# A change to a kernel

A Trainium2 kernel in raw Bass. Each change is traced through the code before it is run; then its result is given, and at the end why.

## The inputs

The reference program's inputs, by name, type and shape:

~~~text
x: float32 [64, 64, 512]
itok_B_0_7: int32 [64]
L0_cond_Wg: float32 [512, 2048]
L0_cond_Wu: float32 [512, 2048]
L0_cond_Wd: float32 [2048, 512]
L0_cond_Ag: float32 [8, 512, 16]
L0_cond_Bg: float32 [8, 16, 2048]
L0_cond_Au: float32 [8, 512, 16]
L0_cond_Bu: float32 [8, 16, 2048]
L0_cond_Ad: float32 [8, 2048, 16]
L0_cond_Bd: float32 [8, 16, 512]
L1_cond_weights: float32 [8, 64, 64]
~~~

## The kernel

This version passes the check below. Parts that the changes do not touch are left out, as marked.

~~~python
from contextlib import ExitStack
import concourse.bass as bass
from concourse import mybir
F32 = mybir.dt.float32
F32R = mybir.dt.float32r
I32 = mybir.dt.int32
ALU = mybir.AluOpType
ACT = mybir.ActivationFunctionType
P = 128
BATCH, SEQ, D, I = 64, 64, 512, 2048
ADAPTERS, RANK = 8, 16
CH = I // P
KT = D // P
GROUPS, GT, HALF = 4, 1024, 512
STEPS = GROUPS * CH
SLOTS = GT // SEQ
QUADS, QS = 4, 4
# ... lines 18 to 25 left out
PAIRS, KC = 16, CH // 2
PPG = PAIRS // GROUPS
HD = D // 2
TR = 2 * RANK
WHI, AHI, WLO, ALO = 0, HD, HD + TR, 2 * HD + TR
# ... lines 31 to 33 left out
XOPS = (B11, T1, T2, B21, T3, B22, NT4)
X_ORDER = [(B11, B21, T1, T2, T3, B22, NT4)] + [XOPS] * (GROUPS - 1)
PRODUCTS = 7
H11, HS1, H22, HS2, H12, HS3, HS4 = range(PRODUCTS)
WD11, WDT1, WDN4, WDT2, WD21, WDT3, WD22 = range(PRODUCTS)
WD_ORDER = (WDT1, WD11, WDN4, WDT2, WD21, WDT3, WD22)
AD_SLOTS = (WD11, WDT1, WDN4, WD21)
AD_SLOT_AFTER = (1, 2, 3, 5)
KIB4 = 4096
def cond_resid_kernel(nc, x, xg, idx, packed, wd, a_gu, b_gu, a_d, b_d, w1, slot_mask, tok_mask, eye, out):
    ctx = ExitStack()
    with ctx:
        def sem(name):
            return ctx.enter_context(nc.semaphore(name))
        slab = ctx.enter_context(nc.sbuf_tensor("slab", [P, 53208], F32))
        base = nc.sbuf_base - 53208 * 4
        def at(name, offset, shape, dt=F32):
            return nc.alloc_sbuf_tensor_at(name, shape, dt, offset=base + offset)
# ... lines 52 to 62 left out
        h_f = [at(f"h_f{i}", 139264 + i * KIB4, [P, GT]) for i in range(2)]
# ... lines 64 to 72 left out
        hs1, hs2, hs3 = [at(f"hs{i + 1}", 204800 + i * 2048, [P, HALF]) for i in range(3)]
# ... lines 74 to 78 left out
        smask = at("smask", 211200, [P, QS])
# ... lines 80 to 82 left out
        wd_homes = {WD11: [("11", 0, KC, WIDE)], WDT1: [("t1a", 18432, 6, WIDE), ("t1b", 200192, 2, WIDE)],
                    WDN4: [("n4", 90112, KC, WIDE)], WDT2: [("t2", 32768, KC, SLIM)], WD21: [("21", 49152, KC, WIDE)],
                    WDT3: [("t3", 67584, KC, SLIM)], WD22: [("22a", 83968, 3, SLIM), ("22b", 112640, 5, SLIM)]}
# ... lines 86 to 101 stand in the diff
        td_m = at("td_m", 197120, [P, 2, TR])
        td_hl = at("td_hl", 197376, [P, 2, 2, 3, RANK], F32R)
        td_t = at("td_t", 198144, [P, 2, P], F32R)
        ad_diff = at("ad_diff", 199168, [P, KC, TR])
        ps = [ctx.enter_context(nc.psum_tensor(f"ps{i}", [P, 2 * D], F32)) for i in range(4)]
        RA = [ps[0][:, 0:D], ps[2][:, 0:D]]
        RB = [ps[0][:, D:2 * D], ps[2][:, D:2 * D]]
        RC = [ps[1][:, 0:D], ps[3][:, 0:D]]
        RD = ps[3][:, D:2 * D]
        RT = ps[1][:, D:2 * D]
# ... lines 112 to 123 left out
        h_stored = [sem(f"h_stored{i}") for i in range(PRODUCTS)]
        hs1_done, hs2_done, hs3_done, hs4_done = sem("hs1_done"), sem("hs2_done"), sem("hs3_done"), sem("hs4_done")
# ... lines 126 to 128 left out
        w_added, w_hi_done, w_lo_done = sem("w_added"), sem("w_hi_done"), sem("w_lo_done")
# ... lines 130 to 132 left out
        p1_done, p2_done, p3_done, p4_done = sem("p1_done"), sem("p2_done"), sem("p3_done"), sem("p4_done")
        p5_done, p6_done, p7_done, l22_done = sem("p5_done"), sem("p6_done"), sem("p7_done"), sem("l22_done")
        p1_kept, p5_kept, u2_kept = sem("p1_kept"), sem("p5_kept"), sem("u2_kept")
        c11_done, u3_done, v22_done, c12_done = sem("c11_done"), sem("u3_done"), sem("v22_done"), sem("c12_done")
        silu1_done, silu2_done = sem("silu1_done"), sem("silu2_done")
        h1_done, h2_done = sem("h1_done"), sem("h2_done")
        tab_in, tab_hi_done, tab_lo_done, tab_stored = sem("tab_in"), sem("tab_hi_done"), sem("tab_lo_done"), sem("tab_stored")
        wd_in = [sem(f"wd_in{i}") for i in range(PRODUCTS)]
        wd12_in, wdy_in, wd21_early = sem("wd12_in"), sem("wdy_in"), sem("wd21_early")
        t1_done, t3_done, t2_done, n4_done = sem("t1_done"), sem("t3_done"), sem("t2_done"), sem("n4_done")
        wdt3_stored, wdn4_stored = sem("wdt3_stored"), sem("wdn4_stored")
# ... lines 144 to 150 stand in the diff
        mix_zero, mix_clear = sem("mix_zero"), sem("mix_clear")
        mix_in = [sem(f"mix_in{i}") for i in range(2)]
        product_done = sem("product_done")
# ... lines 154 to 186 left out
        def load_no(s):
            return s - PIECE * (s // CH)
        block = ctx.enter_context(nc.Block())
        @block.sync
        def _(sp):
            def load_w(s):
                n = load_no(s)
                if n >= 2:
                    sp.wait_ge(w_lo_done, 3 * (n - 2) + 1)
# ... lines 196 to 201 left out
            def store_op(s, op, tile, col):
                g, k = s // CH, chunk_of(s) // 2
                sp.dma_start(h_dram[PPG * g:PPG * (g + 1), op, :, k, :].rearrange("q p t -> p q t"),
                             tile[:, col:col + HALF].rearrange("p (q t) -> p q t", q=PPG)).then_inc(h_stored[op], 16)
            def store_even(s):
                sp.wait_ge(h1_done, s + 1)
                store_op(s, H11, h_f[0], 0)
            def store_odd(s):
                sp.wait_ge(h2_done, s + 1)
                store_op(s, H22, h_f[1], HALF)
                sp.wait_ge(h1_done, s + 1)
                store_op(s, H12, h_f[1], 0)
            def store_s3(n):
                sp.wait_ge(hs3_done, n + 1)
                store_op(2 * n, HS3, hs3, 0)
            def store_s12(n):
                sp.wait_ge(hs1_done, n + 1)
                store_op(2 * n, HS1, hs1, 0)
                sp.wait_ge(hs2_done, n + 1)
# ... lines 221 to 227 stand in the diff
                for half in range(2):
                    r = half * QR + (b % QS) * RANK
                    sp.dma_start(bq_raw[r:r + RANK, b // QS, :, :],
                                 b_gu[0, bass.ds(slot_numbers[b], 1)].rearrange("a r k c -> (a r) k c"))\
                        .then_inc(bq_raw_in[2 * b // SLOTS], 16)
            def gather_b(n, first, last):
# ... lines 234 to 238 left out
                if n >= 2:
                    sp.wait_ge(p4_done, 2 * n - 2)
# ... lines 241 to 246 left out
            def load_parts(op, a, source):
                k = 0
                for w in wd_raw[op]:
                    n = w.shape[1]
                    sp.dma_start(w[:, :, a:a + HD], source[:, k:k + n, :]).then_inc(wd_in[op], 16)
                    k += n
            def load_wd11():
                sp.wait_ge(x_lo_done, 7 * GROUPS)
                load_parts(WD11, WLO, wd[0])
            def load_wd12():
                sp.wait_ge(x_lo_done, 7 * GROUPS)
                sp.wait_ge(t_lo_done, 2 * QUADS * GROUPS)
                for w, k in zip(wd_raw[WDT1], (0, 6)):
                    sp.dma_start(w[:, :, 0:HD], wd[1, :, k:k + w.shape[1], :]).then_inc(wd12_in, 16)
            def load_wd22_early():
                sp.wait_ge(p4_done, STEPS - CH)
                sp.dma_start(wd_y[:, :, :], wd[3]).then_inc(wdy_in, 16)
            def load_wd21_early():
                sp.wait_ge(x_lo_done, 7 * GROUPS)
                sp.dma_start(wd_raw[WD11][0][:, :, 0:HD], wd[2]).then_inc(wd21_early, 16)
            def store_t3():
                sp.wait_ge(t3_done, 4)
                k = 0
                for w in wd_raw[WDT1]:
                    n = w.shape[1]
                    sp.dma_start(wd_dram[0, :, k:k + n, :], w[:, :, 0:HD]).then_inc(wdt3_stored, 16)
                    k += n
            def store_n4():
                sp.wait_ge(n4_done, 4)
                sp.dma_start(wd_dram[1], wd_raw[WD11][0][:, :, 0:HD]).then_inc(wdn4_stored, 16)
            def load_n4():
                sp.wait_ge(wdn4_stored, 16)
                sp.wait_ge(w_lo_done, 3 * (load_no(STEPS - 1) + 1))
                sp.wait_ge(p4_done, STEPS - 1)
                load_parts(WDN4, WLO, wd_dram[1])
            def load_wd21():
                sp.wait_ge(p7_done, STEPS)
                load_parts(WD21, WLO, wd[2])
            def load_wdt3():
                sp.wait_ge(wdt3_stored, 32)
                sp.wait_ge(p4_done, STEPS)
                load_parts(WDT3, HD, wd_dram[0])
            def load_wd22():
                sp.wait_ge(p4_done, STEPS)
                load_parts(WD22, HD, wd[3])
            def load_h(n):
# ... lines 293 to 298 stand in the diff
                    sp.wait_ge(h_lo_done, n - 3)
                sp.wait_ge(h_stored[i], 16 * KC * (p // PPG + 1))
# ... lines 301 to 322 stand in the diff
                    a = number(sp, seq_of(p, b))
                    r = (b % 2) * 3 * RANK
                    sp.dma_start(bd_m[p % 2][r:r + 3 * RANK, b // 2, :].bitcast(F32),
                                 bd_dram[bass.ds(a, 1)].rearrange("a e r d -> (a e r) d")).then_inc(bd_in[p % 2], 16)
# ... lines 327 to 332 left out
                gather_raw(b)
            load_w(2)
            gather_b(1, 0, SLOTS)
# ... lines 336 to 351 stand in the diff
                if s == STEPS - CH + 1:
                    load_wd11()
                    load_wd12()
# ... lines 355 to 359 left out
                    store_t3()
                if s == STEPS - CH + 11:
# ... lines 362 to 370 stand in the diff
            load_wdt3()
            store_odd(STEPS - 1)
# ... lines 373 to 387 stand in the diff
                if i == 5 and p + 2 < PAIRS:
                    load_ad(p + 2)
            p = PAIRS - 1
            for j in (1, 0):
                sp.wait_ge(y_done[j], p + 1)
                sp.dma_start(out[p, :, j], xs[p % 3][:, j, :]).then_inc(y_last_stored, 16)
            sp.wait_ge(y_last_stored, 32)
        @block.gpsimd
        def _(pool):
# ... lines 397 to 415 left out
            def bq0_lo(pair):
                q = slice(2 * pair, 2 * pair + 2)
                pool.wait_ge(bq0_hi_done, pair + 1)
                pool.tensor_tensor(bq[0][:, q, :, WB:2 * WB], bq_raw[:, q, :, :], bq[0][:, q, :, 0:WB].bitcast(F32),
                                   ALU.subtract).then_inc(bq0_lo_done, 1)
            def load_tables():
                pool.wait_ge(p4_done, 2 * CH)
                pool.dma_start(tab_bd[:, :], b_d).then_inc(tab_in, 16)
                pool.dma_start(tab_w1[:, :], w1).then_inc(tab_in, 16)
            def store_tables():
# ... lines 426 to 432 left out
                pool.dma_start(bd_dram[:, 2], tab_bd[:, :]).then_inc(tab_stored, 16)
                pool.dma_start(w1_dram[1].rearrange("a c d -> (a c d)").rearrange("(p f) -> p f", p=P),
# ... lines 435 to 448 stand in the diff
            def make_zeros():
                pool.wait_ge(h_stored[HS3], 16 * STEPS // 2)
                pool.memset(zeros[:, :, :], 0.0).then_inc(mix_zero, 1)
            def load_mix(p):
                if p < 2:
                    pool.wait_ge(mix_clear, 2 * p + 2)
                if p >= 2:
                    for j in range(2):
                        pool.wait_ge(mixed[j], p - 1)
                for b in range(QS):
                    a = number(pool, seq_of(p, b))
                    r = SEQ * (b % 2)
                    for part, tile in enumerate((mix_hi, mix_lo)):
                        pool.dma_start(tile[p % 2][r:r + SEQ, b // 2, r:r + SEQ].bitcast(F32),
                                       w1_dram[part, bass.ds(a, 1)].rearrange("a c d -> (a c) d")).then_inc(mix_in[p % 2], 16)
            def store_y(p):
                for j in range(2):
                    pool.wait_ge(y_done[j], p + 1)
                    pool.dma_start(out[p, :, j], xs[p % 3][:, j, :]).then_inc(y_stored[p % 3], 16)
# ... lines 468 to 470 left out
            pool.tensor_tensor(xst[T3][:, :], xst[B22][:, :], xst[B12][:, :], ALU.subtract).then_inc(t3_first, 1)
# ... lines 472 to 485 left out
            for g in range(1, GROUPS - 1):
                for q in range(QUADS):
                    gather_a(g, q)
            gather_a(GROUPS - 1, 0)
            load_tables()
            store_tables()
            for q in range(1, QUADS):
# ... lines 493 to 504 stand in the diff
        @block.scalar
        def _(act):
# ... lines 507 to 513 left out
            def hi(dst, src):
                return act.activation(dst, src, ACT.Copy)
            def x_hi(g, k):
                src = XOPS[k]
                if src < 4:
                    act.wait_ge(x_in[src], 16 * (g + 1))
                elif g == 0 and src == T3:
                    act.wait_ge(t3_first, 1)
                else:
                    act.wait_ge(x_added[src], g if src == T3 else g + 1)
# ... lines 524 to 526 left out
                hi(xo_hi[k][:, :], xst[src][:, :]).then_inc(x_hi_done, 1)
            def w_hi_raw(s):
                act.wait_ge(w_in[s % 2], 16 * (load_no(s) // 2 + 1))
                if s >= 2:
                    act.wait_ge(p4_done, s - 1)
                hi(w_hi[s % 2][:, 0:3 * WB], raw[s % 2][:, 0:3 * WB]).then_inc(w_hi_done, 1)
            def w_hi_sum(s, half):
                act.wait_ge(w_added, 4 * load_no(s) + 3 + half)
# ... lines 535 to 555 left out
            def keep_p1(s):
                act.wait_ge(p1_done, s + 1)
                if s:
                    act.wait_ge(h1_done, s)
                act.activation(p1_s[:, :], RA[s % 2], ACT.Copy).then_inc(p1_kept, 1)
            def keep_p5(s):
                act.wait_ge(p5_done, s + 1)
                if s:
                    act.wait_ge(u3_done, s)
                act.activation(p5_s[:, :], RC[s % 2], ACT.Copy).then_inc(p5_kept, 1)
            def keep_u2(s):
                act.wait_ge(p6_done, s + 1)
                if s:
                    act.wait_ge(h2_done, s)
                act.activation(u2_s[:, :], RA[s % 2], ACT.Copy).then_inc(u2_kept, 1)
# ... lines 571 to 580 left out
            def wd_hi(op):
                lo_at = WLO if op in AD_SLOTS else HD
                if op == WDT1:
                    act.wait_ge(t1_done, 4)
                    act.wait_ge(wdt3_stored, 32)
                elif op == WDT2:
                    act.wait_ge(t2_done, 4)
                    act.wait_ge(p5_done, STEPS)
                else:
                    act.wait_ge(wd_in[op], 16 * len(wd_raw[op]))
                if op == WD11:
                    act.wait_ge(wdn4_stored, 16)
                for w, r in zip(wd_hl[op], wd_raw[op]):
                    m = hi(w[:, :, 0:HD], wd_y[:, :, :] if op == WDT2 else r[:, :, lo_at:lo_at + HD])
                m.then_inc(wd_hi_done, 1)
            def h_hi(n):
                act.wait_ge(h_in[n % 4], 16 * (n // 4 + 1))
                if n == 0:
                    act.wait_ge(p4_done, STEPS - 2)
                if n == 1:
                    act.wait_ge(p4_done, STEPS)
                if n >= 3:
                    act.wait_ge(product_done, n - 2)
                hi(hh[n % 3][:, :, :], h_raw[n % 4][:, :, :]).then_inc(h_hi_done, 1)
# ... lines 605 to 611 stand in the diff
                    act.wait_ge(product_done, PRODUCTS * (p - 1) + op + 1)
                if op == WDN4:
                    act.wait_ge(ad_diff_done, p + 1)
                j, e = (0, 1, 1, 0)[part], (0, 0, 1, 1)[part]
                k = 0
                for w in wd_hl[op]:
                    n = w.shape[1]
# ... lines 619 to 625 stand in the diff
            def td_hi(p, j):
                act.wait_ge(td_masked[j], p + 1)
                if p:
                    act.wait_ge(td_turned[j], p)
                src = td_m[:, j, :].rearrange("p (s r) -> p s r", s=2)
                hi(td_hl[:, j, :, 0, :], src)
                hi(td_hl[:, j, :, 2, :], src).then_inc(td_hi_done[j], 1)
            def td_turn(p, j):
# ... lines 634 to 637 left out
                        act.wait_ge(product_done, PRODUCTS * p)
                ra, rb, rc, rd = banks(p)
# ... lines 640 to 648 stand in the diff
            def x1_split_hi(p, j):
                if j == 0:
# ... lines 651 to 657 left out
                if p == 0:
                    act.wait_ge(wd_lo_done, WD_ORDER.index(WDT2) + 1)
                hi(x1_hi[:, j, :], xs[p % 3][:, j, :]).then_inc(x1_hi_done[j], 1)
# ... lines 661 to 689 left out
            for s in range(1, STEPS - 1):
                g, c = divmod(s, CH)
                first, last = c == 0 and g > 0, c == CH - 1 and g + 1 < GROUPS
# ... lines 693 to 719 left out
                if last:
                    x_hi(g + 1, 4)
                    x_hi(g + 1, 5)
                if s == STEPS - 5:
                    wd_hi(WDT1)
                if s == STEPS - 3:
                    wd_hi(WD11)
                silu_2(s)
            s = STEPS - 1
# ... lines 729 to 740 stand in the diff
                p, i = divmod(n, PRODUCTS)
                more = p + 1 < PAIRS
# ... lines 743 to 752 left out
                if n == 1:
                    wd_hi(WD21)
                    ad_hi(0, 3)
                if n == 3:
# ... lines 757 to 763 stand in the diff
                if i == 3:
                    td_turn(p, 1)
                if i == 5:
                    td_turn(p, 0)
                if i in AD_SLOT_AFTER and more:
                    ad_hi(p + 1, AD_SLOT_AFTER.index(i))
            p = PAIRS - 1
            for j in (1, 0):
                x1_split_hi(p, j)
        @block.vector
        def _(dve):
            def lo(dst, src, hi):
                return dve.tensor_tensor(dst, src, hi.bitcast(F32), ALU.subtract)
            def x_add(g, k, half):
                dst, a, b, op = ((T3, B22, B12, ALU.subtract), (T1, B12, B11, ALU.subtract),
                                 (T2, B22, T1, ALU.subtract), (NT4, B21, T2, ALU.subtract))[k]
                for src in (a, b):
                    if src < 4:
                        dve.wait_ge(x_in[src], 16 * (g + 1))
                    else:
                        dve.wait_ge(x_added[src], g + 1)
                cols = slice(0, BLK) if half is None else slice(half * HALF, (half + 1) * HALF)
                m = dve.tensor_tensor(xst[dst][:, cols], xst[a][:, cols], xst[b][:, cols], op)
                if half != 0:
                    m.then_inc(x_added[dst], 1)
            def x_lo(g, k):
                dve.wait_ge(x_hi_done, x_turn(g, k) + 1)
                lo(xo_lo[k][:, :], xst[XOPS[k]][:, :], xo_hi[k][:, :]).then_inc(x_lo_done, 1)
            def w_add(s, k):
# ... lines 793 to 801 left out
                if k == 1:
                    dve.tensor_tensor(w[2], c[0], c[3], ALU.subtract).then_inc(w_added, 1)
                if k == 2:
                    dve.wait_ge(w_added, 4 * n + 1)
                    dve.tensor_tensor(w[1], w[0], c[0], ALU.subtract).then_inc(w_added, 1)
                if k == 3:
                    dve.wait_ge(w_added, 4 * n + 3)
                    dve.tensor_tensor(w[3], c[1], w[1], ALU.subtract).then_inc(w_added, 1)
            def w_lo_raw(s):
                dve.wait_ge(w_hi_done, 3 * load_no(s) + 1)
                lo(w_lo[s % 2][:, 0:3 * WB], raw[s % 2][:, 0:3 * WB], w_hi[s % 2][:, 0:3 * WB]).then_inc(w_lo_done, 1)
            def w_lo_sum(s, half):
                dve.wait_ge(w_hi_done, 3 * load_no(s) + 2 + half)
                a, b = half * 2 * WB, 3 * WB + half * 2 * WB
                lo(w_lo[s % 2][:, b:b + 2 * WB], wsum[:, a:a + 2 * WB], w_hi[s % 2][:, b:b + 2 * WB])\
                    .then_inc(w_lo_done, 1)
            def t_mask(g, q):
# ... lines 819 to 823 left out
                dve.tensor_tensor(t_f[:, :].rearrange("p (b t) -> p b t", t=SEQ),
                                  bank[:, 0:QT].rearrange("p (b t) -> p b t", t=SEQ),
                                  smask[:, :].unsqueeze(2).to_broadcast([P, QS, SEQ]), ALU.mult).then_inc(t_masked, 1)
            def t_lo(g, q):
# ... lines 828 to 831 left out
                lo(gate[QR:P, cols], t_f[0:QR, :], gate[0:QR, cols]).then_inc(t_lo_done, 1)
                dve.wait_ge(t_hi_done, 2 * i + 2)
                lo(up[0:QR, cols], t_f[QR:P, :], up[QR:P, cols]).then_inc(t_lo_done, 1)
# ... lines 835 to 838 left out
            def make_u3(s):
                dve.wait_ge(p7_done, s + 1)
                dve.wait_ge(p5_kept, s + 1)
                if s:
                    dve.wait_ge(h2_done, s)
                dve.tensor_tensor(v22[:, :], RA[s % 2], p5_s[:, :], ALU.add).then_inc(u3_done, 1)
            def make_c22(s):
                dve.wait_ge(l22_done, s + 1)
                dve.wait_ge(u3_done, s + 1)
                dve.tensor_tensor(v22[:, :], RD, v22[:, :], ALU.add).then_inc(v22_done, 1)
            def make_c12(s):
                dve.wait_ge(p3_done, s + 1)
                dve.wait_ge(u2_kept, s + 1)
                dve.tensor_tensor(u2_s[:, :], RC[s % 2], u2_s[:, :], ALU.add).then_inc(c12_done, 1)
            def make_h2(s):
                if s < 2:
# ... lines 855 to 866 stand in the diff
            def make_s3(n):
                dve.wait_ge(h1_done, 2 * n + 1)
                dve.wait_ge(h2_done, 2 * n + 1)
                if n:
                    dve.wait_ge(h_stored[HS3], 16 * n)
                dve.tensor_tensor(hs3[:, :], h_f[0][:, 0:HALF], h_f[0][:, HALF:GT], ALU.subtract).then_inc(hs3_done, 1)
            def make_s1(n):
                dve.wait_ge(h2_done, 2 * n + 2)
                if n:
                    dve.wait_ge(h_stored[HS1], 16 * n)
                dve.tensor_tensor(hs1[:, :], h_f[0][:, HALF:GT], h_f[1][:, HALF:GT], ALU.add).then_inc(hs1_done, 1)
# ... lines 878 to 889 stand in the diff
                dve.tensor_tensor(tab_w1[:, :], tab_w1[:, :], tab_w1_hi[:, :].bitcast(F32), ALU.subtract).then_inc(tab_lo_done, 1)
            def quarter(op, m, a):
                w, k = (wd_raw[op][0], 2 * m) if op == WD11 or m < 3 else (wd_raw[op][1], 0)
                return w[:, k:k + 2, a:a + HD]
            def wd_t1(m):
                dve.wait_ge(wd12_in, 32)
                dve.wait_ge(wd_in[WD11], 16)
                out_t1 = wd_raw[WDT1][m // 3][:, 2 * m % 6:2 * m % 6 + 2, WLO:WLO + HD]
                dve.tensor_tensor(out_t1, quarter(WDT1, m, 0), quarter(WD11, m, WLO), ALU.subtract).then_inc(t1_done, 1)
            def wd_t3(m):
# ... lines 900 to 902 left out
                dve.tensor_tensor(out_t3, wd_y[:, 2 * m:2 * m + 2, :], quarter(WDT1, m, 0), ALU.subtract).then_inc(t3_done, 1)
            def wd_t2(m):
# ... lines 905 to 907 left out
                dve.tensor_tensor(y, y, quarter(WDT1, m, WLO), ALU.subtract).then_inc(t2_done, 1)
            def wd_n4(m):
                dve.wait_ge(wd21_early, 16)
                dve.wait_ge(t2_done, m + 1)
                dve.tensor_tensor(quarter(WD11, m, 0), quarter(WD11, m, 0), wd_y[:, 2 * m:2 * m + 2, :], ALU.subtract)\
                    .then_inc(n4_done, 1)
            def wd_lo(op):
                dve.wait_ge(wd_hi_done, WD_ORDER.index(op) + 1)
                a = WLO if op in AD_SLOTS else HD
# ... lines 917 to 930 stand in the diff
                op = AD_SLOTS[part]
                dve.wait_ge(ad_hi_done, 4 * p + part + 1)
                j, e = (0, 1, 1, 0)[part], (0, 0, 1, 1)[part]
                k = 0
                for w in wd_hl[op]:
                    n = w.shape[1]
# ... lines 937 to 943 stand in the diff
                m.then_inc(ad_lo_done, 1)
            def td_first(p, j):
                dve.wait_ge(product_done, PRODUCTS * p + (H11, HS1)[j] + 1)
                ra, rb, rc, rd = banks(p)
                dve.tensor_tensor(td_b[:, j, :], (ra, rc)[j][:, HD:HD + TR], tmask[:, :], ALU.mult).then_inc(td_kept[j], 1)
            def td_add(p, j):
                dve.wait_ge(td_kept[j], p + 1)
                dve.wait_ge(product_done, PRODUCTS * p + (H12, H22)[j] + 1)
                ra, rb, rc, rd = banks(p)
                dve.tensor_tensor(td_f[:, j, :], (rb, rd)[j][:, HD:HD + TR], td_b[:, j, :], ALU.add).then_inc(td_sum[j], 1)
# ... lines 954 to 964 left out
            def add_p1(p):
                dve.wait_ge(product_done, PRODUCTS * p + H11 + 1)
                dve.wait_ge(res_in[p % 3], 16 * (p // 3 + 1))
                dst = part_of(p, 0, 0)
                dve.tensor_tensor(dst, banks(p)[0][:, 0:HD], dst, ALU.add).then_inc(p1_added, 1)
            def add_p5(p):
                dve.wait_ge(product_done, PRODUCTS * p + HS1 + 1)
                dst = part_of(p, 1, 1)
                dve.tensor_tensor(dst, banks(p)[2][:, 0:HD], dst, ALU.add).then_inc(p5_added, 1)
            def add_u2(p):
                dve.wait_ge(product_done, PRODUCTS * p + HS2 + 1)
                dst = part_of(p, 0, 1)
                dve.tensor_tensor(dst, banks(p)[0][:, 0:HD], dst, ALU.add).then_inc(u2_added, 1)
            def add_p4(p):
                dve.wait_ge(lora_21_done, p + 1)
                dst = part_of(p, 1, 0)
                dve.tensor_tensor(dst, banks(p)[3][:, 0:HD], dst, ALU.add).then_inc(p4_added, 1)
            def add_u3(p):
                dve.wait_ge(product_done, PRODUCTS * p + HS3 + 1)
                dve.wait_ge(p4_added, p + 1)
                dst = part_of(p, 1, 0)
                dve.tensor_tensor(dst, banks(p)[0][:, 0:HD], dst, ALU.add).then_inc(u3_added, 1)
# ... lines 987 to 1001 left out
            def x1_split_lo(p, j):
                dve.wait_ge(x1_hi_done[j], p + 1)
                lo(x1_lo[:, j, :], xs[p % 3][:, j, :], x1_hi[:, j, :]).then_inc(x1_lo_done[j], 1)
            def make_y(p, j):
                dve.wait_ge(mixed[j], p + 1)
                ra, rb, rc, rd = banks(p)
                dve.tensor_tensor(xs[p % 3][:, j, :], (rb, rd)[j], xs[p % 3][:, j, :], ALU.add).then_inc(y_done[j], 1)
# ... lines 1009 to 1041 left out
            make_c22(0)
            make_c12(0)
            for s in range(1, STEPS - 1):
                g, c = divmod(s, CH)
                first, last = c == 0 and g > 0, c == CH - 1 and g + 1 < GROUPS
                more = fresh(s + 1)
# ... lines 1048 to 1066 stand in the diff
                if last:
                    for k in range(3):
                        x_lo(g + 1, k)
                late = LATE_T if g == 0 else 0
                if 5 <= c - late < 9 and g + 1 < GROUPS:
                    t_mask(g + 1, c - late - 5)
                if 8 <= c < 15 and g + 1 < GROUPS and c != 11:
                    k = c - 8 if c < 11 else c - 9
                    x_add(g + 1, k // 2 if c < 14 else 2, k % 2)
                make_c11(s)
                if 5 <= c - late < 9 and g + 1 < GROUPS:
# ... lines 1078 to 1083 stand in the diff
                        if s < STEPS - CH + 5:
                            wd_t1(k)
                        elif s < STEPS - CH + 7:
                            wd_t3(k)
                        elif s < STEPS - CH + 9:
# ... lines 1089 to 1107 stand in the diff
            make_s3(s // 2)
            make_s4(s // 2 - 1)
            h_lo(0)
            make_ad_diff(0)
            wd_lo(WDN4)
# ... lines 1113 to 1115 left out
            make_u3(s)
# ... lines 1117 to 1122 left out
            for n in range(PAIRS * PRODUCTS):
# ... lines 1124 to 1139 left out
                if i == 4:
                    add_u2(p)
                if i == 5:
                    td_add(p, 0)
                    td_mask(p, 0)
                    td_lo(p, 0)
                    add_p4(p)
                if i == 6:
                    add_u3(p)
                if n == 0:
                    h_lo(1)
                if n + 2 < PAIRS * PRODUCTS:
                    h_lo(n + 2)
# ... lines 1153 to 1166 stand in the diff
                if i == 2 and p:
                    make_y(p - 1, 0)
                if i == 3 and p:
# ... lines 1170 to 1172 left out
                if i in AD_SLOT_AFTER and more:
                    ad_lo(p + 1, AD_SLOT_AFTER.index(i))
# ... lines 1175 to 1184 left out
        def _(pe):
# ... lines 1186 to 1206 left out
            def lora_a(g, q):
                i = g * QUADS + q
                pe.wait_ge(a_gathered, QS * (i + 1))
# ... lines 1210 to 1217 left out
                for k in range(KT):
                    src = xst[(B11, B12, B21, B22)[2 * (k // 2) + q // 2]][:, (k % 2) * HALF:(k % 2 + 1) * HALF]
# ... lines 1220 to 1332 left out
            def lora_down(p, j, half, bank):
                pe.wait_ge(td_t_done[j], p + 1)
                pe.wait_ge(bd_in[p % 2], 16 * QS * (p // 2 + 1))
                return pe.matmul(bank[:, 0:HD], td_t[0:3 * TR, j, :], bd_m[p % 2][0:3 * TR, j, half * HD:(half + 1) * HD],
                                 start=False, stop=True, skip_group_check=True)
            def mix_tile(p, j):
                pe.wait_ge(mix_in[p % 2], 16 * 2 * QS * (p // 2 + 1))
# ... lines 1340 to 1344 left out
                pe.matmul(bank, mix_hi[p % 2][:, j, :], x1_lo[:, j, :], start=False, stop=True).then_inc(mixed[j], 1)
# ... lines 1346 to 1348 left out
            for n in range(PAIRS * PRODUCTS):
                p, i = divmod(n, PRODUCTS)
                ra, rb, rc, rd = banks(p)
                if n == 0:
                    pe.wait_ge(h1_done, STEPS - 1)
                    pe.wait_ge(c11_done, STEPS - 1)
                    pe.wait_ge(c12_done, STEPS - 1)
                if n == PRODUCTS:
                    pe.wait_ge(h1_done, STEPS)
# ... lines 1358 to 1364 left out
                if p == 0:
                    pe.wait_ge(wd_lo_done, WD_ORDER.index(i) + 1)
                if i in AD_SLOTS:
                    pe.wait_ge(ad_lo_done, 4 * p + AD_SLOTS.index(i) + 1)
                if i == HS2:
                    pe.wait_ge(p1_added, p + 1)
                if i == HS3:
                    pe.wait_ge(u2_added, p + 1)
                if i == HS4:
                    pe.wait_ge(p5_added, p + 1)
                for k in range(KC):
# ... lines 1376 to 1395 stand in the diff
                mix_tile(PAIRS - 1, j)
def kernel(x, itok_B_0_7, L0_cond_Wg, L0_cond_Wu, L0_cond_Wd, L0_cond_Ag, L0_cond_Bg, L0_cond_Au,
           L0_cond_Bu, L0_cond_Ad, L0_cond_Bd, L1_cond_weights):
# ... lines 1399 to 1402 left out
    xf = np.asarray(x).reshape(BATCH * SEQ, D)
# ... lines 1404 to 1437 left out
~~~

## The check

Each version is built for the chip and then run in the instruction-level simulator with its race detector on. The run must end, and the outputs must be finite and agree with the reference within bounds. A version can fail by a data race, a semaphore race, a deadlock, NaN or inf, wrong values, a read of memory that it has not written, or a refusal by the build. The simulator fills memory that was never written with NaN and refuses most reads of bytes that still belong to an earlier tile.

## Change 1, to the kernel above

~~~diff
--- before.py
+++ after.py
@@ -86,16 +86,16 @@
         wd_hl = {op: [at(f"wd_{m}", o, [P, n, w], F32R) for m, o, n, w in v] for op, v in wd_homes.items()}
         wd_raw = {op: [at(f"wd_raw_{m}", o, [P, n, w]) for m, o, n, w in v] for op, v in wd_homes.items()}
         wd_y = at("wd_y", 180224, [P, KC, HD])
-        h_raw = [at(f"h_raw{i}", o, [P, KC, P]) for i, o in enumerate((147456, 151552, 122880, 126976))]
+        h_raw = [at(f"h_raw{i}", o, [P, KC, P]) for i, o in enumerate((147456, 108544, 122880, 126976))]
         hh = [at(f"hh{i}", 155648 + i * 8192, [P, KC, P], F32R) for i in range(3)]
         hl = [at(f"hl{i}", 155648 + i * 8192 + KIB4, [P, KC, P], F32R) for i in range(3)]
-        xs = [at(f"xs{i}", 135168 + i * KIB4, [P, 2, D]) for i in range(3)]
+        xs = [at(f"xs{i}", o, [P, 2, D]) for i, o in enumerate((188416, 139264, 143360))]
         x1_hi = at("x1_hi", 180224, [P, 2, D], F32R)
         x1_lo = at("x1_lo", 184320, [P, 2, D], F32R)
-        bd_m = [at(f"bd_m{i}", 188416 + i * KIB4, [P, 2, D], F32R) for i in range(2)]
-        ad_raw = [at(f"ad_raw{i}", o, [P, QS, 2, KC, RANK]) for i, o in enumerate((108544, 131072))]
-        mix_hi = [at(f"mix_hi{i}", 204800 + i * 2048, [P, 2, P], F32R) for i in range(2)]
-        mix_lo = [at(f"mix_lo{i}", 205824 + i * 2048, [P, 2, P], F32R) for i in range(2)]
+        bd_m = [at(f"bd_m{i}", o, [P, 2, D], F32R) for i, o in enumerate((192512, 135168))]
+        ad_raw = at("ad_raw", 151552, [P, QS, 2, KC, RANK])
+        mix_hi = [at(f"mix_hi{i}", 131072 + i * 2048, [P, 2, P], F32R) for i in range(2)]
+        mix_lo = [at(f"mix_lo{i}", 132096 + i * 2048, [P, 2, P], F32R) for i in range(2)]
         zeros = at("zeros", 208896, [P, 2, P])
         td_b = at("td_b", 196608, [P, 2, TR])
         td_f = at("td_f", 196864, [P, 2, TR])
@@ -144,7 +144,7 @@
         wd_hi_done, wd_lo_done = sem("wd_hi_done"), sem("wd_lo_done")
         h_in = [sem(f"h_in{i}") for i in range(4)]
         h_hi_done, h_lo_done = sem("h_hi_done"), sem("h_lo_done")
-        ad_in = [sem(f"ad_in{i}") for i in range(2)]
+        ad_in = sem("ad_in")
         ad_diff_done, ad_hi_done, ad_lo_done = sem("ad_diff_done"), sem("ad_hi_done"), sem("ad_lo_done")
         bd_in = [sem(f"bd_in{i}") for i in range(2)]
         res_in = [sem(f"res_in{i}") for i in range(3)]
@@ -221,7 +221,7 @@
                 store_op(2 * n, HS2, hs2, 0)
             def store_s4(n):
                 sp.wait_ge(hs4_done, n + 1)
-                store_op(2 * n, HS4, h_f[1], 0)
+                store_op(2 * n, HS4, hs2, 0)
             slot_numbers = {}
             def gather_raw(b):
                 slot_numbers[b] = number(sp, b)
@@ -293,6 +293,9 @@
                 p, i = divmod(n, PRODUCTS)
                 if n == 0:
                     sp.wait_ge(p4_done, STEPS - 2)
+                if n == 1:
+                    sp.wait_ge(w_lo_done, 3 * (load_no(STEPS - 1) + 1))
+                    sp.wait_ge(p4_done, STEPS - 1)
                 if n == 2:
                     sp.wait_ge(p4_done, STEPS)
                 if n >= 4:
@@ -301,22 +304,19 @@
                 sp.dma_start(h_raw[n % 4][:, :, :], h_dram[p, i]).then_inc(h_in[n % 4], 16)
             def load_ad(p):
                 if p == 0:
-                    sp.wait_ge(w_lo_done, 3 * (load_no(STEPS - 1) + 1))
-                    sp.wait_ge(p4_done, STEPS - 1)
-                if p == 1:
-                    sp.wait_ge(h1_done, STEPS)
-                    sp.wait_ge(u3_done, STEPS)
-                if p >= 2:
-                    sp.wait_ge(ad_lo_done, 4 * (p - 1))
+                    sp.wait_ge(p4_done, STEPS - 2)
+                else:
+                    sp.wait_ge(ad_lo_done, 4 * p)
                 for b in range(QS):
                     a = number(sp, seq_of(p, b))
-                    sp.dma_start(ad_raw[p % 2][:, b, :, :, :].rearrange("p e k r -> p (e k r)"),
-                                 a_d[bass.ds(a, 1)].rearrange("a p c -> (a p) c")).then_inc(ad_in[p % 2], 16)
+                    sp.dma_start(ad_raw[:, b, :, :, :].rearrange("p e k r -> p (e k r)"),
+                                 a_d[bass.ds(a, 1)].rearrange("a p c -> (a p) c")).then_inc(ad_in, 16)
             def load_bd(p):
                 if p == 0:
                     sp.wait_ge(tab_stored, 16 * 5)
-                if p < 2:
                     sp.wait_ge(p4_done, STEPS)
+                if p == 1:
+                    sp.wait_ge(h2_done, STEPS)
                 if p >= 2:
                     sp.wait_ge(lora_22_done, p - 1)
                 for b in range(QS):
@@ -336,16 +336,18 @@
             for s in range(1, STEPS):
                 if fresh(s + 2):
                     load_w(s + 2)
+                if s % 2:
+                    store_even(s - 1)
+                else:
+                    store_odd(s - 1)
                 if s >= 2 and s // 2 + 1 < GROUPS * PIECES:
                     at = s % 2 * (SLOTS // 2)
                     gather_b(s // 2 + 1, at, at + SLOTS // 2)
                 if s % 2:
-                    store_even(s - 1)
+                    store_s3(s // 2)
                     if s >= 3:
                         store_s4(s // 2 - 1)
-                    store_s3(s // 2)
                 else:
-                    store_odd(s - 1)
                     store_s12(s // 2 - 1)
                 if s % CH == 2 and s // CH + 1 < GROUPS:
                     load_x(s // CH + 1)
@@ -362,9 +364,9 @@
                     store_n4()
                 if s == STEPS - 2:
                     load_h(0)
-                    load_h(1)
+                    load_ad(0)
             load_n4()
-            load_ad(0)
+            load_h(1)
             load_wd21()
             load_h(2)
             load_h(3)
@@ -373,15 +375,16 @@
             load_wd22()
             load_h(4)
             load_h(5)
+            load_bd(0)
+            load_h(6)
             load_ad(1)
-            load_bd(0)
-            store_s12(STEPS // 2 - 1)
-            load_h(6)
             for n in range(3, PAIRS * PRODUCTS):
                 p, i = divmod(n, PRODUCTS)
                 if n + 4 < PAIRS * PRODUCTS:
                     load_h(n + 4)
                 if n == 5:
+                    store_s12(STEPS // 2 - 1)
+                if n == 8:
                     store_s4(STEPS // 2 - 1)
                 if i == 3 and p + 1 < PAIRS:
                     load_bd(p + 1)
@@ -435,14 +438,15 @@
                                tab_w1[:, :]).then_inc(tab_stored, 16)
             def load_res(p):
                 if p == 0:
-                    pool.wait_ge(h2_done, STEPS)
+                    pool.wait_ge(p4_done, STEPS)
                 if p == 1:
                     pool.wait_ge(h_stored[H11], 16 * STEPS // 2)
                     pool.wait_ge(hs3_done, STEPS // 2)
                     pool.wait_ge(hs2_done, STEPS // 2)
                 if p == 2:
                     pool.wait_ge(h_stored[H22], 16 * STEPS // 2)
-                    pool.wait_ge(h_stored[HS4], 16 * STEPS // 2)
+                    pool.wait_ge(h_stored[H12], 16 * STEPS // 2)
+                    pool.wait_ge(hs4_done, STEPS // 2)
                 if p >= 3:
                     pool.wait_ge(y_stored[p % 3], 32 * (p // 3))
                 pool.dma_start(xs[p % 3][:, :, :], x[p]).then_inc(res_in[p % 3], 16)
@@ -493,12 +497,12 @@
                 gather_a(GROUPS - 1, q)
             load_res(0)
             make_zeros()
+            load_mix(0)
             load_res(1)
-            load_mix(0)
             for p in range(1, PAIRS):
+                load_mix(p)
                 if p + 1 < PAIRS:
                     load_res(p + 1)
-                load_mix(p)
                 store_y(p - 1)
             for i in range(3):
                 pool.wait_ge(y_stored[i], 32 * ((PAIRS - 1 - i + 2) // 3))
@@ -605,7 +609,7 @@
             def ad_hi(p, part):
                 op = AD_SLOTS[part]
                 if part == 0:
-                    act.wait_ge(ad_in[p % 2], 16 * QS * (p // 2 + 1))
+                    act.wait_ge(ad_in, 16 * QS * (p + 1))
                 if p == 0:
                     act.wait_ge(wd_hi_done, WD_ORDER.index(op) + 1)
                 else:
@@ -619,7 +623,7 @@
                     if op == WDN4:
                         src = ad_diff[:, k:k + n, :].rearrange("p k (s r) -> p k s r", s=2)
                     else:
-                        src = ad_raw[p % 2][:, 2 * j:2 * j + 2, e, k:k + n, :].rearrange("p s k r -> p k s r")
+                        src = ad_raw[:, 2 * j:2 * j + 2, e, k:k + n, :].rearrange("p s k r -> p k s r")
                     m = hi(w[:, :, AHI:AHI + TR].rearrange("p k (s r) -> p k s r", s=2), src)
                     k += n
                 m.then_inc(ad_hi_done, 1)
@@ -640,9 +644,8 @@
                 hi(td_t[0:3 * TR, j, :], (rb, rd)[j][0:3 * TR, 3 * P:4 * P]).then_inc(td_t_done[j], 1)
             def clear_mix():
                 act.wait_ge(mix_zero, 1)
-                act.wait_ge(h_stored[HS1], 16 * STEPS // 2)
-                act.wait_ge(h_stored[HS2], 16 * STEPS // 2)
-                act.wait_ge(hs4_done, STEPS // 2)
+                act.wait_ge(h1_done, STEPS)
+                act.wait_ge(u3_done, STEPS)
                 for i in range(2):
                     hi(mix_hi[i][:, :, :], zeros[:, :, :]).then_inc(mix_clear, 1)
                     hi(mix_lo[i][:, :, :], zeros[:, :, :]).then_inc(mix_clear, 1)
@@ -729,12 +732,12 @@
             keep_p1(s)
             h_hi(0)
             keep_p5(s)
-            wd_hi(WDN4)
-            keep_u2(s)
             ad_hi(0, 0)
             ad_hi(0, 1)
+            keep_u2(s)
+            wd_hi(WDN4)
+            ad_hi(0, 2)
             silu_1(s)
-            ad_hi(0, 2)
             wd_hi(WDT2)
             silu_2(s)
             for n in range(PAIRS * PRODUCTS):
@@ -757,7 +760,7 @@
                     wd_hi(WDT3)
                 if n == 4:
                     wd_hi(WD22)
-                if n == 6:
+                if n == 3:
                     clear_mix()
                 if i == 0 and p:
                     x1_split_hi(p - 1, 1)
@@ -855,12 +858,17 @@
                     dve.wait_ge(bq0_lo_done, 2)
                 elif s % 2:
                     dve.wait_ge(h_stored[H22], 16 * (s // 2))
+                    dve.wait_ge(hs1_done, s // 2)
+                else:
+                    dve.wait_ge(hs1_done, s // 2)
+                    dve.wait_ge(hs3_done, s // 2)
                 dve.wait_ge(silu2_done, s + 1)
                 dve.wait_ge(v22_done, s + 1)
                 dve.tensor_tensor(h_f[s % 2][:, HALF:GT], u2_s[:, :], v22[:, :], ALU.mult).then_inc(h2_done, 1)
             def make_h1(s):
                 if s >= 2:
-                    dve.wait_ge(h_stored[HS4 if s % 2 else H11], 16 * (s // 2))
+                    dve.wait_ge(h_stored[H12 if s % 2 else H11], 16 * (s // 2))
+                    dve.wait_ge(hs4_done if s % 2 else hs2_done, s // 2)
                 dve.wait_ge(silu1_done, s + 1)
                 dve.wait_ge(p4_done, s + 1)
                 dve.tensor_tensor(h_f[s % 2][:, 0:HALF], RA[s % 2], p1_s[:, :], ALU.mult).then_inc(h1_done, 1)
@@ -878,12 +886,13 @@
             def make_s2(n):
                 dve.wait_ge(hs1_done, n + 1)
                 if n:
-                    dve.wait_ge(h_stored[HS2], 16 * n)
+                    dve.wait_ge(h_stored[HS4], 16 * n)
                 dve.tensor_tensor(hs2[:, :], hs1[:, :], h_f[0][:, 0:HALF], ALU.subtract).then_inc(hs2_done, 1)
             def make_s4(n):
                 dve.wait_ge(hs2_done, n + 1)
-                dve.wait_ge(h_stored[H12], 16 * (n + 1))
-                dve.tensor_tensor(h_f[1][:, 0:HALF], h_f[1][:, 0:HALF], hs2[:, :], ALU.subtract).then_inc(hs4_done, 1)
+                dve.wait_ge(h1_done, 2 * n + 2)
+                dve.wait_ge(h_stored[HS2], 16 * (n + 1))
+                dve.tensor_tensor(hs2[:, :], h_f[1][:, 0:HALF], hs2[:, :], ALU.subtract).then_inc(hs4_done, 1)
             def table_lo():
                 dve.wait_ge(tab_hi_done, 2)
                 dve.tensor_tensor(tab_bd[:, :], tab_bd[:, :], tab_bd_hi[:, :].bitcast(F32), ALU.subtract).then_inc(tab_lo_done, 1)
@@ -917,14 +926,21 @@
                 for w, r in zip(wd_hl[op], wd_raw[op]):
                     m = lo(w[:, :, a:a + HD], wd_y[:, :, :] if op == WDT2 else r[:, :, a:a + HD], w[:, :, 0:HD])
                 m.then_inc(wd_lo_done, 1)
+            def wd_lo_quarter(op, m):
+                dve.wait_ge(wd_hi_done, WD_ORDER.index(op) + 1)
+                t, k = (m // 3, 2 * m % 6) if op == WDT1 else (0, 2 * m)
+                w, r = wd_hl[op][t][:, k:k + 2, :], wd_raw[op][t][:, k:k + 2, :]
+                n = lo(w[:, :, WLO:WLO + HD], r[:, :, WLO:WLO + HD], w[:, :, 0:HD])
+                if m == 3:
+                    n.then_inc(wd_lo_done, 1)
             def h_lo(n):
                 dve.wait_ge(h_hi_done, n + 1)
                 lo(hl[n % 3][:, :, :], h_raw[n % 4][:, :, :], hh[n % 3][:, :, :]).then_inc(h_lo_done, 1)
             def make_ad_diff(p):
-                dve.wait_ge(ad_in[p % 2], 16 * QS * (p // 2 + 1))
+                dve.wait_ge(ad_in, 16 * QS * (p + 1))
                 if p:
                     dve.wait_ge(ad_lo_done, 4 * p - 1)
-                a = [ad_raw[p % 2][:, 2:4, e, :, :].rearrange("p s k r -> p k s r") for e in range(2)]
+                a = [ad_raw[:, 2:4, e, :, :].rearrange("p s k r -> p k s r") for e in range(2)]
                 dve.tensor_tensor(ad_diff[:, :, :].rearrange("p k (s r) -> p k s r", s=2), a[1], a[0], ALU.subtract)\
                     .then_inc(ad_diff_done, 1)
             def ad_lo(p, part):
@@ -937,7 +953,7 @@
                     if op == WDN4:
                         src = ad_diff[:, k:k + n, :].rearrange("p k (s r) -> p k s r", s=2)
                     else:
-                        src = ad_raw[p % 2][:, 2 * j:2 * j + 2, e, k:k + n, :].rearrange("p s k r -> p k s r")
+                        src = ad_raw[:, 2 * j:2 * j + 2, e, k:k + n, :].rearrange("p s k r -> p k s r")
                     m = lo(w[:, :, ALO:ALO + TR].rearrange("p k (s r) -> p k s r", s=2), src,
                            w[:, :, AHI:AHI + TR].rearrange("p k (s r) -> p k s r", s=2))
                     k += n
@@ -1048,19 +1064,20 @@
                 make_h2(s - 1)
                 make_h1(s - 1)
                 if first:
+                    x_lo(g, 4)
                     x_lo(g, 5)
                     x_lo(g, 6)
                 if more:
                     for k in range(4):
                         w_add(s + 1, k)
                     w_lo_raw(s + 1)
-                if s % 2:
+                if s % 2 == 0:
+                    make_s1(s // 2 - 1)
+                    make_s2(s // 2 - 1)
+                elif not last:
                     make_s3(s // 2)
                     if s >= 3:
                         make_s4(s // 2 - 1)
-                else:
-                    make_s1(s // 2 - 1)
-                    make_s2(s // 2 - 1)
                 if more:
                     w_lo_sum(s + 1, 0)
                     w_lo_sum(s + 1, 1)
@@ -1078,6 +1095,16 @@
                     t_lo(g + 1, c - late - 5)
                 if s == 2 * CH + 2:
                     table_lo()
+                if last:
+                    x_lo(g + 1, 3)
+                make_u3(s)
+                make_c22(s)
+                if c == 14 and g + 1 < GROUPS:
+                    x_add(g + 1, 3, None)
+                make_c12(s)
+                if last:
+                    make_s3(s // 2)
+                    make_s4(s // 2 - 1)
                 if STEPS - CH + 3 <= s < STEPS - CH + 11:
                     m = (s - (STEPS - CH + 3)) % 2 * 2
                     for k in (m, m + 1):
@@ -1089,19 +1116,10 @@
                             wd_t2(k)
                         else:
                             wd_n4(k)
-                if last:
-                    x_lo(g + 1, 3)
-                make_u3(s)
-                make_c22(s)
-                if c == 14 and g + 1 < GROUPS:
-                    x_add(g + 1, 3, None)
-                if s == STEPS - 5:
-                    wd_lo(WDT1)
-                if s == STEPS - 3:
-                    wd_lo(WD11)
-                make_c12(s)
-                if last:
-                    x_lo(g + 1, 4)
+                if STEPS - 5 <= s < STEPS - 1:
+                    m = (s - (STEPS - 5)) % 2 * 2
+                    for k in (m, m + 1):
+                        wd_lo_quarter(WDT1 if s < STEPS - 3 else WD11, k)
             s = STEPS - 1
             make_h2(s - 1)
             make_h1(s - 1)
@@ -1153,14 +1171,14 @@
                 if n == 1:
                     wd_lo(WD21)
                     ad_lo(0, 3)
-                if n == 2:
-                    make_s1(STEPS // 2 - 1)
-                    make_s2(STEPS // 2 - 1)
                 if n == 3:
                     wd_lo(WDT3)
                 if n == 4:
                     wd_lo(WD22)
-                if n == 5:
+                if n == 6:
+                    make_s1(STEPS // 2 - 1)
+                    make_s2(STEPS // 2 - 1)
+                if n == 9:
                     make_s4(STEPS // 2 - 1)
                 if i == 0 and p:
                     x1_split_lo(p - 1, 1)
@@ -1376,20 +1394,21 @@
                     m = down(n, k, i in (H11, HS1, H22, H12))
                     if k == KC - 1:
                         m.then_inc(product_done, 1)
-                    if i == HS1 and p and k == 1:
+                    at = i, k
+                    if p and at == ((HS2, 5) if p == 1 else (HS1, 1)):
                         mix_tile(p - 1, 0)
-                    if i == HS1 and p and k == 5:
+                    if p and at == ((HS2, 6) if p == 1 else (HS1, 5)):
                         mix_tile(p - 1, 1)
-                    if i == HS2 and k == 5:
+                    if at == ((HS2, 7) if p else (HS3, 5)):
                         turn(p, 1)
-                    if i == H12 and k == 4:
+                    if at == ((H12, 4) if p else (HS4, 1)):
                         lora_down(p, 1, 0, rd).then_inc(lora_21_done, 1)
-                    if i == HS3 and k == 5:
+                    if at == ((HS3, 5) if p else (HS4, 3)):
                         turn(p, 0)
-                    if i == HS4 and k == 2:
+                    if at == ((HS4, 2) if p else (HS4, 6)):
                         lora_down(p, 0, 0, rb).then_inc(lora_11_done, 1)
                         lora_down(p, 0, 1, rc)
-                    if i == HS4 and k == 5:
+                    if at == ((HS4, 5) if p else (HS4, 6)):
                         pe.wait_ge(u3_added, p + 1)
                         lora_down(p, 1, 1, ra).then_inc(lora_22_done, 1)
             for j in (1, 0):
~~~

### Trace

1. The hunks in order.
- Layout: h_raw1 moves to 108544; xs to 188416, 139264, 143360; bd_m to 192512 and 135168; ad_raw becomes one tile at 151552; mix tiles move to 131072..135168.
- `ad_in` becomes one semaphore. `store_s4` reads hs2.
- `load_h(1)` gains two waits; `load_ad` and `load_bd` change waits.
- The sync queue is reordered: even/odd stores move earlier, s3 precedes s4, load_ad(0) comes early, and the last s12/s4 stores come later.
- `load_res` waits change; pool issues load_mix before load_res.
- ACT: ad_hi indexing, clear_mix waits and place (n == 3), tail order.
- DVE: make_h1, make_h2, make_s2, make_s4 waits; `wd_lo_quarter`; the order within the s loop; s1/s2 at n == 6, s4 at n == 9.
- PE: places of mix_tile, turn and lora_down for p == 0 and p == 1.

2. Byte map. The h_raw and ad_raw tiles are 4096 B per partition (KC·P·4 = 4096; QS·2·KC·RANK·4 = 4·2·8·16·4 = 4096). xs is 2·512·4 = 4096, bd_m 4096, a mix tile 2·128·4 = 1024.
- 108544..112640 was ad_raw0 and is now h_raw1; 22a ends at 83968 + 3·SLIM·4 bytes, and 22b begins at 112640. n4 starts at 90112; WIDE = HD + TR + HD + TR = 576 words gives 8·2304 = 18432, ending at 108544. No overlap.
- mix_hi0 131072, mix_lo0 132096, mix_hi1 133120, mix_lo1 134144, ending at 135168. bd_m1 is 135168..139264, xs1 139264..143360 (h_f0), xs2 143360..147456 (h_f1), h_raw0 147456..151552, ad_raw 151552..155648.
- WDT2 tile `wd_y` is 180224 + 8·1024 = 188416. xs0 188416..192512, bd_m0 192512..196608, td_b 196608. The t1b home is 200192 + 2·2304 = 204800, where hs1 starts. The map is disjoint among the new tiles.

3. hs2 as S4 carrier. Do hs2's writers and readers stay ordered? make_s2(n) waits `h_stored[HS4], 16 * n`, so the previous S4 store has landed before hs2 is rewritten. make_s4(n) waits hs2_done n+1, h1_done 2n+2 and `h_stored[HS2], 16 * (n + 1)`, so the S2 store has landed before the in-place write. h_f1's low half is now only read: H12 store and make_s4. make_h1 for odd s waits h_stored[H12] 16·(s//2) and hs4_done s//2. At s = 3: H12 store 1 and S4(0). The writers and readers line up.

4. make_h1 even: h_stored[H11] s//2, hs2_done s//2. Readers of h_f0 low: make_s3(n), make_s2(n), H11 store. s3 precedes s2 only through hs3_done? make_h1(2) waits hs2_done ≥ 1, which make_s2(0) posts; make_s3(0) is earlier on the DVE queue. Is that enough? make_h2 runs just before make_h1 in the same order `make_h2(s - 1)`, `make_h1(s - 1)` and waits hs3_done, so DVE has passed that wait. h_f0 high: readers S3, S1; make_h2 even waits both. h_f1 high: H22 store and S1; waits both. This closes on the printed lines.

5. Loop order for deadlock. DVE at iteration s runs make_h2/h1(s-1), then s even: s1,s2(s//2-1); s odd: s3(s//2), s4(s//2-1).
- s = 2: h(1), make_s1(0), s2(0). s = 3: h(2): h1(2) needs hs2_done 1 and H11 store 1; then make_s3(1) needs h_stored[HS3] 16; s4(0) needs the HS2 store.
- SP s = 1: store_even(0), store_s3(0): needs hs3_done 1, DVE s = 1. s = 2: store_odd(1), store_s12(0). s = 3: store_even(2), store_s3(1), store_s4(0). DVE s = 4: h(3) needs H12 store 1 (SP s = 2), hs4_done 1 (s = 3); make_s2(1) needs the HS4 store 1, SP s = 3 after store_s3(1), posted by DVE at s = 3. No cycle.
- When `last` (s = 15, odd), s3 and s4 go after make_c12; the next h(15) is in s = 16, later. SP's store_s3(7) at s = 15 waits for a later DVE point, holding load_w(18). Does the DVE s = 15 need anything behind store_s3(7) on SP? `gather_b` stands before it, and load_x(1) was at s = 2. Nothing printed requires it.

6. x_lo(g, 4) moves from the end of last to `first` of the next iteration. Its order is x_lo 3 at s = 15, then 4, 5, 6 at s = 16, after make_h2/h1(15). Could PE's work at s = 15 or 16 need it before h(15)? x_lo waits x_hi_done, and ACT does x_hi(g+1, 4) and 5 before silu_2(15). PE's first product of step 16 needs x_lo counts in lines left out; make_h2(15) and make_h1(15) need p4_done 16, silu1/silu2(15), v22, all of step 15. PE finishes step 15 without group g+1 operands, unless an xo slot reuse interleaves; the PE order is left out. make_h2(15) and make_h1(15) need only step 15 PE products, so the product of step 16 merely waits. xo_hi[4] is overwritten only after its ACT wait on the old reader. No cycle shows.

7. wd quarters. wd_t1(m) at s = 51..54, t3 at 55, n4 to 58 (STEPS = 64, CH = 16: window 51..58). wd_lo_quarter(WDT1) at s = 59, 60 and WD11 at 61, 62; the loop ends at 62. ACT does wd_hi(WDT1) at s = 59 before silu_2(59), WD11 at 61. DVE at s = 59 waits wd_hi_done 1 after make_c12(59); ACT's wd_hi(WDT1) waits t1_done 4 and wdt3_stored 32. SP `store_t3()` was called before the `s == STEPS - CH + 11` test, at an unprinted step; n4 store at s = 59. ACT wd_hi(WD11) waits wdn4_stored, s = 61.
- Could SP at 59 stall? store_n4 sits at the end of SP iteration 59, needing n4_done 4 from DVE s = 58. SP s = 59 store_s3(29) needs DVE 59 earlier in body. Fine.
- Quarter tiles: WDT1 t = m//3, k = 2m%6: m = 0,1,2 → tile a at 0,2,4; m = 3 → tile b, 0. WD11: 2m. All eight KC planes are covered; inc at m == 3 only. wd_lo_done count stays one per op, and one in-order queue gives the completion of the earlier three.

8. wd_hi order in the tail. Now ACT: ad_hi(0,0), ad_hi(0,1), keep_u2, wd_hi(WDN4), ad_hi(0,2). WD_ORDER is (WDT1, WD11, WDN4, WDT2, ...). ad_hi(0,0) is WD11, waiting wd_hi_done ≥ 2: posted. ad_hi(0,1) is WDT1: ≥ 1. ad_hi(0,2) is WDN4: ≥ 3, posted just before, and waits ad_diff_done 1. ad_in ≥ 64: load_ad(0) on SP at s = 62 after load_h(0), waiting p4_done 62.
- Does SP reach load_ad(0) without ACT's tail? At s = 62 it does store_odd(61), store_s12(30), then load_h(0). The waits need DVE s ≤ 62. Fine.
- ACT keep_u2 now follows ad_hi(0,1), which depends only on that load. wd_hi(WDN4) waits wd_in[WDN4] from load_n4, which waits p4_done 63 and w_lo_done; PE finishes step 62's p4 before. load_n4 comes after SP s = 63: store_even(62), store_s3(31), store_s4(30). store_s3(31) needs hs3_done 32, DVE's tail `make_s3(s // 2)`, then make_s4(30), which is printed after make_h2/h1(62). make_s3(31) needs no ACT tail work. OK.
- DVE: h_lo(0), make_ad_diff(0), wd_lo(WDN4), which waits ACT wd_hi(WDN4), behind keep_u2(63) (p6_done 64, h2_done 63). PE p6 of step 63 needs printed-out lines; the DVE's make_u3(63) comes after wd_lo(WDN4) and needs p5_kept. PE p7 of 63 into RA[1] cannot overwrite u2's bank until u2_kept. Does PE p6 wait on DVE's u3 of step 63? make_u3 needs p7_done, which comes after p6. p6 preceding p7 is suggested by the keep order p1, p5, u2, silu_1; the passing code had wd_hi(WDN4) before keep_u2, so the new order only puts wd_lo(WDN4) behind p6. RA[s%2] for p6 is shared with p1, kept earlier. Closes as far as printed.

9. SP tail: load_h(1) waits met; load_wd21: p7_done 64; load_h(2); load_h(3); load_wdt3 p4_done 64; store_odd(63): h2_done 64, h1_done 64; load_wd22; load_h(4): h_lo_done 1; load_h(5): h_lo_done 2, DVE h_lo(1) at n = 0. load_bd(0): tab_stored, p4. load_h(6): h_lo_done 3. load_ad(1): ad_lo_done 4, and the fourth ad_lo(0,3) is at DVE n = 1. Then n = 3: load_h(7) h_lo_done 4; n = 3 load_bd(1); n = 5 store_s12(31): DVE makes s1,s2 at n == 6. SP holds load_h(10) and later. DVE at n = 6 does h_lo(8) before, if that line precedes; load_h(8), (9) were issued at n = 4, 5. h_lo(8) needs ACT h_hi(8), which needs product_done 6. No cycle.
- h_lo(9) is DVE n = 7. store_s4(31) at SP n = 8, after load_h(12), which waits h_lo_done 9 (n = 6). DVE s4 at n = 9 after h_lo(11). load_h(11) is issued at SP n = 7. load_h(14) onwards needs HS1, p = 2, after. load_h(n) waits for h_stored 16·KC·(p//PPG+1): group 0 only for early p. Closes.

10. Late s1/s2/s4 against reuse of h_f. make_s1(31) at n = 6 reads h_f0 and h_f1 high; s2 reads h_f0 low; s4(31) at n = 9 reads h_f1 low. xs1 over h_f0: load_res(1) waits H11 stored, hs3_done 32, hs2_done 32. The H11 count: 16·STEPS//2 = 512. xs2 over h_f1: H22, H12 and hs4_done; S1 precedes S4 through hs2_done. xs1 arrival: DVE add_p1(1) at p = 1, i = 1 or so (n ≈ 8) waits res_in[1].
- Pool order: load_res(0), make_zeros, load_mix(0), load_res(1), load_mix(1), load_res(2), store_y(0). load_mix(0) waits mix_clear 2, ACT clear at n == 3: mix_zero, h1_done 64, u3_done 64. load_res(1) waits hs2_done 32 (DVE n = 6), before add_p1(1). load_res(2) needs hs4_done (n = 9), before p = 2. load_mix(1) needs mix_clear 4.
- make_s2(31) at n = 6 waits h_stored[HS4] 16·31: store_s4(30) at SP s = 63. make_s4(31) waits HS2 stored 32: SP n = 5 store. Fine.

11. clear_mix over 131072..135168. Old ad_raw1 was there with waits `h1_done, STEPS` and `u3_done, STEPS`, and these are now clear_mix's, consistent with p1_s and p5_s there. make_zeros writes 208896..210944, hs3's bytes (204800+4096 = 208896..210944): waits HS3 stored 512. Good. bd_m1 at 135168 over u2_s: h2_done 64 is posted by make_h2, which reads u2_s. It also reads v22 at an unprinted address; if v22 were there, the same reader.

12. xs0 at 188416 and bd_m0 at 192512 sit where bd_m lay, whose wait was p4_done 64; both keep it. ad_raw at 151552 was h_raw1, loaded after p4_done 62; load_ad(0) keeps that. h_raw1 at 108544 was ad_raw0, with w_lo_done and p4_done 63; load_h(1) takes both. h_hi(1) and h_lo(1) follow h_in[1].

13. Single ad_raw: load_ad(p) waits ad_lo_done 4p. ad_lo(p−1) parts are DVE reads; ACT's ad_hi reads precede through ad_hi_done. WDN4 uses ad_diff; make_ad_diff(p−1) is on DVE before ad_lo part 2, and ad_lo(·,3) completion follows. ad_in counts 64 per p; the next load starts only after the count was consumed, so no mixing. Timing: ad_lo(p, 3) is at i = 5 of p−1; load_ad(p+2) is called at SP i = 5 of p, waiting ad_lo_done 4(p+2), i.e. ad_lo(p+1, 3) at DVE i = 5 of p. SP at n issues load_h(n+4), needing h_lo_done n+1, far behind. DVE at n = i5 needs h_lo(n+2), loaded earlier. ad_lo(p+1,·) at p = 0: load_ad(1) is early. ad_hi(1,0) at i = 1 of p = 0: DVE's ad_lo(0,3) is at n = 1, before ad_lo(1,0). ACT at n = 1 does ad_hi(0,3), then ad_hi(1,0) waits ad_in 128; SP load_ad(1) follows load_h(6), which needs h_lo_done 3 from DVE n = 0. ACT waits there until the load lands; DVE n = 1 supplies ad_lo(0,3) after wd_lo(WD21), whose wd_hi came first on ACT. ad_lo(0,3) waits ad_hi_done 4: posted. No cycle, provided h_hi(3) for DVE h_lo(3) at n = 1 precedes on ACT, an omitted line. ad_hi(1,0) also waits product_done 1 only.

14. PE moves. p == 0: turn(0,1) at (HS3,5), lora_down(0,1,0) at (HS4,1), turn(0,0) at (HS4,3), the rest at (HS4,6). Does DVE or ACT demand earlier posts that PE's own later products wait on? DVE at i = 5 runs add_p4(0), waiting lora_21_done 1. H order is H11 0, HS1 1, H22 2, HS2 3, H12 4, HS3 5, HS4 6. DVE at n = 5 blocks on add_p4 until PE's (HS4,1), in n = 6. Can PE enter n = 6? It needs hh/hl(6): h_lo(6) is DVE n = 4. wd_lo_done ≥ 7's index i+1 = 7: WD22's wd_lo is at n = 4. p5_added 1 precedes. Yes.
- lora_down(0,1,0) needs td_t_done[1]: ACT td_turn(p,1) at i = 3, waiting the turn from PE (HS3,5). ACT is held at n = 3 until PE n = 5, k = 5. Does PE reaching that need ACT after td_turn at n = 3?ACT does `wd_hi(WDT3)` and `clear_mix` first at n = 3, then td_turn. PE n = 5 needs wd_lo_done 6 (WDT3, DVE n = 3), h_lo(5) (DVE n = 3) and u2_added, posted by DVE i = 4 before its wd_lo(WD22). So PE reaches k = 5, ACT goes on to wd_hi(WD22), and PE n = 6 gets wd_lo_done 7. Not a cycle.
- (HS4,6): `pe.wait_ge(u3_added, p + 1)`; DVE add_u3 at i = 6 comes before h_lo(8) and waits p4_added, met from (HS4,1). td_t_done[0] needs turn(0,0) at (HS4,3), earlier.

15. p == 1 mix at (HS2,5) is n = 10. DVE at n = 9 does make_s4 and then make_y(0, 0), waiting mixed[0] ≥ 1. PE n = 10 needs h_lo(10), DVE n = 8, and p1_added 2, needing xs1, loaded after DVE n = 6. Released, DVE reaches n = 10; turn(1,1) at (HS2,7) comes after both mix tiles, so its td_lo input can be made. mix_in[0] needs ACT n = 3 only. lora_down(…, rc) still falls at k = 6, before HS4's last chunk at k = 7.

16. Weighing. No byte overlap, unordered pair or cycle was found. The riskiest access is the late make_s1/s2/s4(31) read of h_f beneath xs1 and xs2; `pool.wait_ge(hs2_done, STEPS // 2)` and `pool.wait_ge(hs4_done, STEPS // 2)` close it. The next risk is the tail and p == 0 chain through left-out ACT, DVE and PE lines. The forecast is a pass.

Verdict before the run: it passes the check (chance of passing: 77 in 100).

### Result

The version deadlocked.

~~~text
DeadlockException: Deadlock detected!
simulate(): machine quiescent with 46 timeline(s) still parked — deadlock:
  core 0 I-10705: parked on SemWait { wait: SyncWait { sync_type: semaphore, id: 224, ant_name: Some("td_turned1"), wait_mode: sem_ge_imm, wait_value: Some(1), wait_reg: None }, receive_overhead_ns: 8 }
  core 0 I-14620: parked on SemWait { wait: SyncWait { sync_type: semaphore, id: 196, ant_name: Some("ad_hi_done"), wait_mode: sem_ge_imm, wait_value: Some(7), wait_reg: None }, receive_overhead_ns: 7 }
  core 0 I-20509: parked on SemWait { wait: SyncWait { sync_type: semaphore, id: 210, ant_name: Some("u2_added"), wait_mode: sem_ge_imm, wait_value: Some(1), wait_reg: None }, receive_overhead_ns: 29 }
[cut]
~~~

## Trying a fix

The message, which is cut, shows waits for `td_turned1` 1, `ad_hi_done` 7 and `u2_added` 1. 7 is `4 * p + part + 1` for `ad_lo(1, 2)`, so DVE stands at n = 3. The matching `ad_hi(1, 2)` is behind `td_turn(0, 1)` on ACT, which waits for PE's `turn(0, 1)`. The change moved that turn from (HS2, 5) to (HS3, 5), behind PE's wait for `u2_added` at i = 5. DVE posts it in `add_u2(0)` at n = 4, behind `ad_lo(1, 2)`. The ring is closed. A repair must let ACT issue `ad_hi(1, 2)` before it waits for the late turn. Moving `td_turn(0, 1)` to i = 5 on ACT does so and keeps PE's new places. `td_turn(0, 0)` already stands at i = 5, and its turn needs no later DVE slot.

~~~diff
--- before.py
+++ after.py
@@ -765,7 +765,9 @@
                 if i == 0 and p:
                     x1_split_hi(p - 1, 1)
-                if i == 3:
+                if i == 3 and p:
                     td_turn(p, 1)
                 if i == 5:
+                    if p == 0:
+                        td_turn(p, 1)
                     td_turn(p, 0)
                 if i in AD_SLOT_AFTER and more:
~~~

ACT now reaches `ad_hi(1, 2)` and `wd_hi(WD22)` without PE's turn, so DVE passes n = 3, `add_u2` releases PE, and `turn(0, 1)` feeds `td_turn(0, 1)` before `lora_21_done` is needed. At n = 5 `ad_lo(1, 3)` waits only for PE at (HS4, 3), whose inputs come earlier. The risk is a left-out ACT or DVE line at n = 4 or 5, or a race in the new layout that the deadlock hid. A pass is more likely than not. Chance of passing: 77 in 100.

The patched version passed the check.

The pass confirms that the ring is gone; the patched version was not run on a chip. It cures the fault and keeps PE's new places: for p = 0 ACT merely takes `td_turn(0, 1)` at i = 5. The try's "must" is too strong: `turn(0, 1)` back at (HS2, 5) would break the ring too, but would take back that part of the change. That the new place on ACT closes no other ring rests in part on left-out ACT, DVE and PE lines, and there on the run.

## Why change 1 failed

The rule comes from the code: each engine meets its waits in program order, so a wait holds all that its queue has behind it. Before the change the turn stood in product 3, whose added wait is `p1_added`, and needed nothing from behind ACT's wait. A chip would hang too: the Trainium skill on debugging hangs lists an unsatisfiable set of semaphore waits as a cause.

The trace in hindsight. Step 14 went wrong. It asked whether PE at n = 5 needs ACT work after `td_turn`, saw the need for `u2_added`, "posted by DVE i = 4", and concluded "So PE reaches k = 5". It assumed that DVE gets through n = 3 while ACT is held there. Only `wd_lo(WDT3)` and `h_lo(5)` were listed for DVE at n = 3; `ad_lo(p + 1, AD_SLOT_AFTER.index(i))` was not. Step 13 had used that schedule for parts 0 and 3 and skipped part 2.

Step 15, on p == 1, puts the `rc` call at k = 6; that holds only for p = 0, and for later p it is (HS4, 2). Four more slips are harmless to the verdict. Step 1 gives PE's moves as for p == 0 and p == 1, but `turn(p, 1)` moves to (HS2, 7) for every later p as well. Step 7 misplaces the quarters: by `if s < STEPS - CH + 5:` and the tests after it, `wd_t1` runs at s = 51 and 52, `wd_t3` at 53 and 54, `wd_t2` at 55 and 56, and `wd_n4` at 57 and 58. Step 9 says that `load_h(14)` needs HS1; it loads H11 of p = 2, and HS1 of that pair is `load_h(15)`. Step 11 gives zeros 2048 bytes; [P, 2, P] of fp32 is 1024, so it ends at 209920, still inside hs3. The run of the patched version showed no second fault.

To carry over. When a change moves a producer later on one engine but leaves the consumer's wait in place, list everything queued behind that wait on the consumer's engine, and check whether the producer's engine needs any of it, directly or through other engines, before it can reach the producer.
